# A change to a kernel

A Trainium2 kernel in Tile for eight cores. Each change is traced through the code before it is run; then its result is given, and at the end why.

## The inputs

From the reference program:

~~~python
kernel_name = 'mk_seq_postln_d1_jaxref_r8_7fd003'
~~~

The reference program's inputs, by name, type and shape, before any split over the cores:

~~~text
L0_attn_x: bfloat16 [8, 256, 128]
L0_ffn_wqkv: bfloat16 [2, 128, 1536]
L0_ffn_q_scale: bfloat16 [2, 64]
L0_ffn_k_scale: bfloat16 [2, 64]
L0_ffn_wo: bfloat16 [2, 512, 128]
L0_ffn_ln_g: bfloat16 [2, 128]
L0_ffn_ln_b: bfloat16 [2, 128]
L0_ffn_w1: bfloat16 [2, 128, 682]
L0_ffn_b1: bfloat16 [2, 682]
L0_ffn_w2: bfloat16 [2, 341, 128]
L0_ffn_b2: bfloat16 [2, 128]
~~~

## The kernel

This version passes the check below.

~~~python
import math
from contextlib import ExitStack
import ml_dtypes
import numpy as np
import concourse.bass as bass
from concourse import mybir
F32 = mybir.dt.float32
BF = mybir.dt.bfloat16
ALU = mybir.AluOpType
ACT = mybir.ActivationFunctionType
AX = mybir.AxisListType
NEG = -1.0e30
LN_EPS = 1e-5
SS_SCALE = float(2.0**20)
R_BACK = float(2.0**10)
R_CLIP = 1e12 / R_BACK
LN_EXP_SET = "natural_log_exp_and_others"
GELU_SET = "gelu_and_others"
CT1 = 136
def input_shard_spec():
    return {"L0_attn_x": (("core_a", "core_b", "hbm"), None, None)}
def _consts():
    p = np.arange(128)
    ident = np.eye(128, dtype=np.float32)
    m0 = np.where((p[None, :] <= p[:, None]) & (p[:, None] - p[None, :] <= 64), 0.0, NEG)
    m1 = np.full((128, 128), NEG)
    for q in range(64):
        for c in range(64):
            if c <= q:
                m1[q, c] = 0.0
                m1[64 + q, 64 + c] = 0.0
            if c >= q:
                m1[q, 64 + c] = 0.0
                m1[64 + q, c] = 0.0
    cen = ident - 1.0 / 128.0
    ones_mean = np.full((128, 128), 1.0 / 128.0)
    mask4 = np.zeros((128, 4))
    mask4[p, (p // 8) % 4] = 1.0
    ind = np.zeros((128, 2))
    ind[:64, 0] = 1.0
    ind[64:, 1] = 1.0
    one = np.ones((128, 2))
    itop, ibot = ident.copy(), ident.copy()
    itop[64:] = 0.0
    ibot[:64] = 0.0
    pack = [ident, mask4, ind, one, m0, m0.T, m1, m1.T, cen, ones_mean, itop, ibot]
    names = ["ident", "mask4", "ind", "one", "m0", "mt0", "m1", "mt1", "cen", "mean", "itop", "ibot"]
    offs, o = {}, 0
    for n, a in zip(names, pack):
        offs[n] = (o, a.shape[1])
        o += a.shape[1]
    arr = np.concatenate(pack, axis=1).astype(ml_dtypes.bfloat16)
    n = 256
    dh = 64
    half = np.arange(0, dh, 2, dtype=np.float64)
    inv = 1.0 / 10000.0 ** (half / dh)
    t = np.arange(n, dtype=np.float64)
    fr = t[:, None] * inv[None, :]
    base = (half + 0.4 * dh) / (1.4 * dh)
    sc = base[None, :] ** ((t - n // 2) / 32.0)[:, None]
    cos, sin = np.cos(fr), np.sin(fr)
    tab = np.zeros((2, 128, 2, 2, 64))
    for s, f in ((0, sc * 8.0), (1, 1.0 / sc)):
        f = f * R_BACK
        c2 = np.concatenate([cos * f, cos * f], axis=1)
        s2 = np.concatenate([sin * f, -sin * f], axis=1)
        tab[:, :, 0, s, :] = c2.reshape(2, 128, 64)
        tab[:, :, 1, s, :] = s2.reshape(2, 128, 64)
    tab = tab.transpose(1, 0, 2, 3, 4).reshape(128, 512).astype(np.float32)
    return arr, offs, tab
def kernel(tc, ins, outs):
    nc = tc.nc
    E = mybir.EngineType
    with ExitStack() as st:
        sb = st.enter_context(tc.tile_pool(name="sb", bufs=1))
        wk = st.enter_context(tc.tile_pool(name="wk", bufs=2))
        ps = st.enter_context(tc.tile_pool(name="ps", bufs=8, space=bass.MemoryType.PSUM))
        st.enter_context(tc.manual_schedule(engines={E.PE, E.Activation, E.DVE, E.Pool, E.SP}))
        every = sb.tile([128, 8, 2, 128], BF, name="every")
        cc = st.enter_context(tc.collective(replica_groups=[list(range(8))], shared_outs=[every[:]], sems=2))
        _body(tc, nc, sb, wk, ps, cc, every, ins, outs)
def _body(tc, nc, sb, wk, ps, cc, every, ins, outs):
    x_in = ins["L0_attn_x"]
    wqkv_in, wo_in = ins["L0_ffn_wqkv"], ins["L0_ffn_wo"]
    w1_in, w2_in = ins["L0_ffn_w1"], ins["L0_ffn_w2"]
    carr, offs, tabarr = _consts()
    cdram = nc.inline_tensor(carr, name="consts_bf")
    tdram = nc.inline_tensor(tabarr, name="rope_tab")
    def bank(shape, dt=F32):
        return ps.tile(shape, dt, name="bank")
    V, S, G, T = nc.vector, nc.scalar, nc.gpsimd, nc.tensor
    mm = T.matmul
    acc = dict(start=False, stop=True, skip_group_check=True)
    ct1 = sb.tile([128, CT1], BF, name="ct1")
    ct2 = sb.tile([128, carr.shape[1] - CT1], BF, name="ct2")
    xt = sb.tile([128, 2, 128], BF, name="xt")
    nc.scalar.dma_start(out=ct1[:], in_=cdram[:, 0:CT1])
    nc.sync.dma_start(out=xt[:], in_=x_in[0].rearrange("(p two) d -> p two d", two=2))
    S.preload_act_table_set(LN_EXP_SET)
    def C(n):
        o, w = offs[n]
        return ct1[:, o : o + w] if o < CT1 else ct2[:, o - CT1 : o - CT1 + w]
    ident = C("ident")
    W, WO, W1, W2 = [], [], [], []
    for l in range(2):
        W.append(sb.tile([128, 3, 8, 64], BF, name=f"wqkv{l}"))
        WO.append(sb.tile([128, 4, 128], BF, name=f"wo{l}"))
        W1.append(sb.tile([128, 2, 384], BF, name=f"w1_{l}"))
        W2.append(sb.tile([128, 3, 128], BF, name=f"w2_{l}"))
    tabf = sb.tile([128, 512], F32, name="tabf")
    qsk = sb.tile([128, 2, 2, 64], BF, name="qsk")
    lnr = sb.tile([128, 2, 2], BF, name="lnr")
    b1r = sb.tile([128, 2, 2, 3], BF, name="b1r")
    xv = sb.tile([128, 16, 9], BF, name="xv")
    H = [sb.tile([128, 257], BF, name=f"h{l}") for l in range(2)]
    OT = [sb.tile([128, 4, 257], BF, name=f"ot{l}") for l in range(2)]
    U = [sb.tile([128, 3, 257], BF, name=f"u{l}") for l in range(2)]
    epst = sb.tile([128, 1], F32, name="epst")
    mhalf = sb.tile([128, 1], F32, name="mhalf")
    G.memset(mhalf[:], -0.5)
    V.memset(epst[:], LN_EPS)
    G.memset(xv[:], 1.0)
    G.memset(H[0][:, 0:1], 0.0)
    G.memset(H[0][0:64, 256:257], 0.0)
    G.memset(b1r[64:128, :, 0, 2:3], 0.125)
    G.memset(b1r[64:128, :, 1, 2:3], 8.0)
    for l in range(2):
        G.memset(W1[l][:, :, 341:384], 0.0)
        G.memset(W2[l][:, 2, :], 0.0)
        G.memset(OT[l][:, :, 0:1], 0.0)
        G.memset(U[l][:, :, 0:1], 0.0)
    nc.sync.dma_start(out=tabf[:], in_=tdram[:, :])
    for s, nm in ((0, "L0_ffn_q_scale"), (1, "L0_ffn_k_scale")):
        nc.sync.dma_start(out=qsk[:, :, s, :], in_=ins[nm][:, :].unsqueeze(0).to_broadcast([128, 2, 64]))
    nc.sync.dma_start(out=W[0][:].rearrange("p s h d -> p (s h d)"), in_=wqkv_in[0])
    nc.sync.dma_start(out=ct2[:], in_=cdram[:, CT1:])
    for l in range(2):
        if l:
            nc.sync.dma_start(out=W[l][:].rearrange("p s h d -> p (s h d)"), in_=wqkv_in[l])
        for g in range(2):
            nc.sync.dma_start(
                out=WO[l][64 * g : 64 * g + 64, :, :],
                in_=wo_in[l, 256 * g : 256 * g + 256, :].rearrange("(i d) m -> d i m", d=64),
            )
        nc.sync.dma_start(out=W1[l][:, :, 0:341], in_=w1_in[l].rearrange("p (s c) -> p s c", s=2))
        if not l:
            for k, nm in enumerate(("L0_ffn_ln_g", "L0_ffn_ln_b")):
                nc.sync.dma_start(out=lnr[:, k, :], in_=ins[nm][:, :].rearrange("l p -> p l"))
            for k in range(4):
                b1 = ins["L0_ffn_b1"][k // 2, 341 * (k % 2) : 341 * (k % 2) + 341]
                nc.sync.dma_start(out=b1r[:, k // 2, k % 2, 0:2], in_=b1[0:256].rearrange("(c p) -> p c", p=128))
                nc.sync.dma_start(out=b1r[0:85, k // 2, k % 2, 2:3], in_=b1[256:341].unsqueeze(1))
        nc.sync.dma_start(out=W2[l][:, 0:2, :], in_=w2_in[l, 0:256, :].rearrange("(c p) m -> p c m", p=128))
        nc.sync.dma_start(out=W2[l][0:85, 2, :], in_=w2_in[l, 256:341, :])
        nc.sync.dma_start(out=W2[l][85:86, 2, :], in_=ins["L0_ffn_b2"][l : l + 1, :])
    junk = sb.tile([128, 512], BF, name="junk")
    V.memset(junk[:], 0.0)
    def warm(b, n, w):
        for _ in range(n):
            mm(b, junk[:, 0:128], junk[:, 0:w], start=True, stop=True)
    def ln_stats(src_ap, tag, rows=slice(0, 128)):
        stt = wk.tile([128, 6], F32, name="bst_" + tag)
        V.bn_stats(stt[rows], src_ap)
        mv = wk.tile([128, 2], F32, name="bmv_" + tag)
        V.bn_aggr(mv[rows], stt[rows])
        r = wk.tile([128, 1], F32, name="rs_" + tag)
        lv = wk.tile([128, 1], F32, name="lv_" + tag)
        S.activation(lv[rows], mv[rows, 1:2], ACT.Ln, bias=epst[rows])
        S.activation(r[rows], lv[rows], ACT.Exp, scale=-0.5)
        return mv, r
    def ln_apply(src_ap, out_ap, st, rows=slice(0, 128)):
        mv, r = st
        V.tensor_scalar(out_ap, src_ap, mv[rows, 0:1], r[rows], op0=ALU.subtract, op1=ALU.mult)
    lnc = sb.tile([128, 2], F32, name="lnc")
    RS, B1C = [None, None], [None, None]
    def prep_bias(l):
        pb = bank([128, 2, 3])
        for k in range(6):
            cs = slice(128 * (k % 3), 128 * (k % 3) + 128)
            mm(pb[:, k // 3, k % 3 : k % 3 + 1], W1[l][:, k // 3, cs], lnr[:, 1, l : l + 1], start=True, stop=True)
        b1c = sb.tile([128, 2, 3], BF, name=f"b1c{l}")
        V.tensor_tensor(b1c[:], pb[:], b1r[:, l], op=ALU.add)
        B1C[l] = b1c
    def prep_rs(l):
        rs = sb.tile([128, 8], F32, name=f"wors{l}")
        V.tensor_reduce(rs[:], WO[l][:].rearrange("p i (f m) -> p (i f) m", f=2), axis=AX.X, op=ALU.add)
        V.tensor_scalar(rs[:], rs[:], -1.0 / 128.0, None, op0=ALU.mult)
        RS[l] = rs
    x0 = sb.tile([128, 2, 128], BF, name="x0")
    xTs = sb.tile([128, 128], BF, name="xTs")
    xm4 = sb.tile([128, 4, 128], BF, name="xm4")
    pxT = [bank([128, 128]), bank([128, 128])]
    warm(pxT[0][:], 19, 128)
    for b in pxT:
        mm(b[:], xt[:, 0, :], ident, start=True, stop=True)
    lna = ln_stats(xt[:, 1, :], "a")
    S.activation(xTs[:], pxT[0][:], ACT.Copy)
    V.tensor_tensor(
        xm4[:],
        pxT[1][:].unsqueeze(1).to_broadcast([128, 4, 128]),
        C("mask4").unsqueeze(2).to_broadcast([128, 4, 128]),
        op=ALU.mult,
    )
    ln_apply(xt[:, 1, :], x0[:, 1, :], lna)
    S.activation(xv[:, :, 0:8], xt[:, 0, :].rearrange("p (h e) -> p h e", h=16), ACT.Copy)
    sc0 = 1.0 / math.sqrt(8.0)
    negm0 = sb.tile([128, 16], BF, name="negm0")
    P0 = sb.tile([128, 16, 64], BF, name="P0")
    sbk = []
    for rg in range(4):
        b = bank([128, 4, 64])
        sbk.append(b)
        if rg == 0:
            warm(b[:, 0:2, :], 8, 128)
        r = slice(32 * rg, 32 * rg + 32)
        for sg in range(2):
            c = slice(64 * sg, 64 * sg + 64)
            mm(b[c, :, :], xTs[r, c], xm4[r, :, c], start=True, stop=True, tile_position=(32 * rg, 64 * sg))
    po = bank([128, 16, 9])
    warm(po[:].rearrange("p h e -> p (h e)")[:, 0:128], 6, 128)
    for rg in range(4):
        V.tensor_reduce(negm0[:, 4 * rg : 4 * rg + 4], sbk[rg][:], axis=AX.X, op=ALU.max, negate=True)
    def s0_max(rg):
        for sg in range(2):
            c = slice(64 * sg, 64 * sg + 64)
            for j in range(4):
                k = 4 * rg + j
                mm(sbk[rg][c, j, :], negm0[c, k : k + 1].to_broadcast([64, 64]), ident[c, c], **acc)
        S.activation(P0[:, 4 * rg : 4 * rg + 4, :], sbk[rg][:], ACT.Exp, scale=sc0)
    def s0_pv(rg):
        for h in range(4 * rg, 4 * rg + 4):
            for sg in range(2):
                c = slice(64 * sg, 64 * sg + 64)
                mm(po[c, h, :], P0[c, h, :], xv[c, h, :], start=True, stop=True)
    s0_max(0)
    s0_max(1)
    for rg in range(4):
        if rg + 2 < 4:
            s0_max(rg + 2)
        s0_pv(rg)
    rd0 = sb.tile([128, 16], F32, name="rd0")
    V.reciprocal(rd0[:], po[:, :, 8])
    a0 = sb.tile([128, 16, 8], F32, name="a0")
    V.tensor_tensor(a0[:], po[:, :, 0:8], rd0[:].unsqueeze(2).to_broadcast([128, 16, 8]), op=ALU.mult)
    r0 = sb.tile([128, 128], F32, name="r0")
    V.tensor_tensor(r0[:], a0[:].rearrange("p h e -> p (h e)"), xt[:, 0, :], op=ALU.add)
    lnb = ln_stats(r0[:], "b")
    ln_apply(r0[:], x0[:, 0, :], lnb)
    pT0 = [bank([128, 2, 128]), bank([128, 2, 128])]
    warm(pT0[0][:, 0, :], 42, 128)
    for b in pT0:
        for par in (1, 0):
            mm(b[:, par, :], x0[:, par, :], ident, start=True, stop=True)
    pv = [b[:].rearrange("p r i -> p i r") for b in pT0]
    S.activation(H[0][0:64, 0:256].rearrange("p (i r) -> p i r", r=2), pv[0][0:64], ACT.Copy)
    V.tensor_copy(H[0][64:128, 1:257].rearrange("p (i r) -> p i r", r=2), pv[1][64:128])
    tab, WOC = [None] * 2, [None] * 2
    def prep_tab(l):
        tb = sb.tile([128, 2, 2, 8, 64], BF, name=f"tab{l}")
        tab[l] = tb
        for t in range(2):
            for ab in range(2):
                o = 128 * (2 * t + ab)
                G.tensor_tensor(
                    tb[:, t, ab].rearrange("p (i s) d -> p i (s d)", s=2),
                    tabf[:, o : o + 128].unsqueeze(1).to_broadcast([128, 4, 128]),
                    qsk[:, l, :, :].rearrange("p s d -> p (s d)").unsqueeze(1).to_broadcast([128, 4, 128]),
                    op=ALU.mult,
                )
    def prep_wo(l):
        woc = sb.tile([128, 4, 2, 128], BF, name=f"woc{l}")
        rsv = RS[l][:].rearrange("p (i f) -> p i f", f=2)
        for f in range(2):
            same = slice(64 * f, 64 * f + 64)
            other = slice(64 - 64 * f, 128 - 64 * f)
            sbc = rsv[:, :, f : f + 1].to_broadcast([128, 4, 64])
            G.tensor_tensor(woc[:, :, f, same], WO[l][:, :, same], sbc, op=ALU.add)
            G.tensor_copy(woc[:, :, f, other], sbc)
        WOC[l] = woc
    QK, VT, RAB = {}, {}, {}
    def qkv(l):
        Hl, Wl, tb = H[l], W[l], tab[l]
        hT = [Hl[:, 128 * t : 128 * t + 128] for t in range(2)]
        AB = [wk.tile([128, 2, 4, 2, 2, 64], BF, name="AB") for t in range(2)]
        rrs = [wk.tile([128, 16], F32, name=f"rr{t}") for t in range(2)]
        lns = [wk.tile([128, 16], F32, name=f"lns{t}") for t in range(2)]
        sqs, pss, pqk = {}, {}, {}
        def proj_t(t, g):
            pqT = bank([128, 4, 128])
            if (l, t, g) == (0, 0, 0):
                warm(pqT[:, 0, :], 4, 128)
            for c in range(4):
                s, h = c % 2, 4 * g + 2 * (c // 2)
                mm(pqT[:, c, :], Wl[:, s, h : h + 2, :].rearrange("p h d -> p (h d)"), hT[t], start=True, stop=True)
            sqs[t, g] = pqT
        def square(t, g):
            sq = wk.tile([128, 4, 128], BF, name=f"sq{g}")
            S.activation(sq[:], sqs[t, g][:], ACT.Square)
            sqs[t, g] = sq
        def values(t):
            pvv = bank([128, 512])
            mm(pvv[:], hT[t], Wl[:, 2, :, :], start=True, stop=True)
            v = wk.tile([128, 8, 64], BF, name=f"v{t}")
            VT[t] = v
            return v[:].rearrange("p h d -> p (h d)"), pvv[:]
        def proj(t, g):
            p = bank([128, 8, 64])
            mm(
                p[:].rearrange("p (h s) d -> p h s d", s=2),
                hT[t],
                Wl[:, 0:2, 4 * g : 4 * g + 4, :].rearrange("p s h d -> p h s d"),
                start=True,
                stop=True,
            )
            pqk[t, g] = p
        def sums(t, g):
            if t not in pss:
                pss[t] = bank([128, 16])
            for c in range(4):
                k = 8 * g + 4 * (c // 2) + c % 2
                mm(pss[t][:, k : k + 3 : 2], sqs[t, g][:, c, :], C("ind"), start=True, stop=True)
        def ln(t, ks):
            S.activation(lns[t][:, ks], pss[t][:, ks], ACT.Ln, scale=SS_SCALE)
        def ex(t, ks):
            S.activation(rrs[t][:, ks], lns[t][:, ks], ACT.Exp, scale=-0.5)
        def norm(t, g):
            qn = wk.tile([128, 8, 64], BF, name=f"qn{g}")
            r = rrs[t][:, 8 * g : 8 * g + 8].unsqueeze(2).to_broadcast([128, 8, 64])
            V.scalar_tensor_tensor(qn[:], r, R_CLIP, pqk[t, g][:], op0=ALU.min, op1=ALU.mult)
            pqk[t, g] = qn
        def rot(t, g, eng):
            qn = pqk[t, g]
            A = AB[t][:, 0, :, :, g, :].rearrange("p i s d -> p (i s) d")
            B = AB[t][:, 1, :, :, g, :].rearrange("p i s (f e) -> p (i s) f e", f=2)
            halves = lambda a: a.rearrange("p k (f e) -> p k f e", f=2)
            V.tensor_tensor(A, qn[:], tb[:, t, 0], op=ALU.mult)
            eng.tensor_tensor(B[:, :, ::-1, :], halves(qn[:]), halves(tb[:, t, 1]), op=ALU.mult)
        g0, g1 = slice(0, 8), slice(8, 16)
        proj_t(0, 0)
        proj_t(0, 1)
        square(0, 0)
        square(0, 1)
        yield
        va = values(0)
        V.tensor_copy(*va)
        proj(0, 0)
        sums(0, 0)
        ln(0, g0)
        ex(0, g0)
        proj_t(1, 0)
        sums(0, 1)
        ln(0, g1)
        ex(0, g1)
        proj_t(1, 1)
        square(1, 0)
        square(1, 1)
        proj(0, 1)
        vb = values(1)
        proj(1, 0)
        sums(1, 0)
        sums(1, 1)
        proj(1, 1)
        ln(1, slice(0, 16))
        ex(1, slice(0, 16))
        S.activation(*vb, ACT.Copy)
        vm = wk.tile([128, 8, 64], BF, name="vmix")
        VT["mix"] = vm
        G.tensor_copy(vm[64:128], VT[0][64:128])
        norm(0, 0)
        norm(0, 1)
        rot(0, 0, G)
        rot(0, 1, G)
        norm(1, 0)
        norm(1, 1)
        rot(1, 0, G)
        rot(1, 1, V)
        G.tensor_copy(vm[0:64], VT[1][0:64])
        RAB.update({0: AB[0], 1: AB[1]})
        yield
    def attention(l, t):
        c0 = 128 * t
        AB = RAB[t]
        v, vm = VT[t], VT["mix"]
        mS, mT = (C("m0"), C("mt0")) if t == 0 else (C("m1"), C("mt1"))
        pSs = []
        for g in range(2):
            pS = bank([128, 4, 128])
            mm(pS[:], ident, mS.unsqueeze(1).to_broadcast([128, 4, 128]), start=True, stop=True)
            pSs.append(pS)
        yield
        qk = wk.tile([128, 4, 2, 128], BF, name=f"qk{t}")
        QK[t] = qk
        prs = [bank([128, 2, 2, 128]) for _ in range(2)]
        for ab in range(2):
            for hf in range(2):
                for ii in range(2):
                    for s in range(2):
                        first = dict(start=True, stop=True) if ab + ii + s == 0 else acc
                        lhs = AB[:, ab, 2 * hf + ii, s].rearrange("p g d -> p (g d)")
                        mm(prs[hf][:, ii, s, :], lhs, ident, **first)
                if ab == 1:
                    S.activation(qk[:, 2 * hf : 2 * hf + 2, :, :], prs[hf][:], ACT.Copy)
            yield
        k0 = QK[0]
        negm = wk.tile([128, 8], BF, name="negm")
        grs = [slice(0, 64), slice(64, 128)]
        nk = 128 if t == 0 else 64
        for i in range(4):
            for g, gr in enumerate(grs):
                mm(pSs[g][:, i, 0:nk], qk[gr, i, 0, :], qk[gr, i, 1, 0:nk], **acc)
        for i in range(4):
            for g, gr in enumerate(grs):
                if t == 1:
                    mm(pSs[g][0:64, i, 64:128], qk[gr, i, 0, 0:64], k0[gr, i, 1, 64:128], **acc)
                    mm(pSs[g][64:128, i, 64:128], qk[gr, i, 0, 64:128], qk[gr, i, 1, 64:128], **acc)
        for g in range(2):
            pS = pSs[g]
            V.tensor_reduce(negm[:, 4 * g : 4 * g + 4], pS[:], axis=AX.X, op=ALU.max, negate=True)
        yield
        pSTs = []
        for g in range(2):
            pST = bank([128, 4, 128])
            mm(pST[:], ident, mT.unsqueeze(1).to_broadcast([128, 4, 128]), start=True, stop=True)
            pSTs.append(pST)
        for i in range(4):
            if t == 0:
                for g, gr in enumerate(grs):
                    mm(pSTs[g][:, i, :], qk[gr, i, 1, :], qk[gr, i, 0, :], **acc)
            else:
                for g, gr in enumerate(grs):
                    mm(pSTs[g][0:64, i, :], qk[gr, i, 1, 0:64], qk[gr, i, 0, :], **acc)
                    mm(pSTs[g][64:128, i, 0:64], k0[gr, i, 1, 64:128], qk[gr, i, 0, 0:64], **acc)
                for g, gr in enumerate(grs):
                    mm(pSTs[g][64:128, i, 64:128], qk[gr, i, 1, 64:128], qk[gr, i, 0, 64:128], **acc)
        yield
        PT = []
        for g in range(2):
            for i in range(4):
                k = 4 * g + i
                mm(pSTs[g][:, i, :], negm[:, k : k + 1].to_broadcast([128, 128]), ident, **acc)
            pt = wk.tile([128, 4, 128], BF, name=f"pt{g}")
            S.activation(pt[:], pSTs[g][:], ACT.Exp)
            PT.append(pt)
        yield
        pd = bank([128, 8])
        pn = bank([128, 4, 128])
        for g in range(2):
            for i in range(4):
                mm(pd[:, 4 * g + i : 4 * g + i + 1], PT[g][:, i, :], C("one")[:, 0:1], start=True, stop=True)
        for i in range(4):
            for g, gr in enumerate(grs):
                h = 4 * g + i
                if t == 0:
                    mm(pn[gr, i, :], v[:, h, :], PT[g][:, i, :], start=True, stop=True)
                else:
                    mm(pn[gr, i, 0:64], vm[:, h, :], PT[g][:, i, 0:64], start=True, stop=True)
            if t == 1:
                for g, gr in enumerate(grs):
                    h = 4 * g + i
                    mm(pn[gr, i, 64:128], v[:, h, :], PT[g][:, i, 64:128], start=True, stop=True)
        rd = wk.tile([128, 8], BF, name="rd")
        with nc.allow_low_precision(reason="softmax denominators multiply bf16 values"):
            V.reciprocal(rd[:], pd[:])
        nsb = wk.tile([128, 4, 128], BF, name="nsb")
        for k in range(2):
            S.activation(nsb[:, 2 * k : 2 * k + 2, :], pn[:, 2 * k : 2 * k + 2, :], ACT.Copy)
        yield
        pR = bank([128, 4, 128])
        for i in range(4):
            for g in range(2):
                k = 4 * g + i
                mm(pR[64 * g : 64 * g + 64, i, :], rd[:, k : k + 1].to_broadcast([128, 64]), ident, start=True, stop=True)
        for k in range(2):
            if k == 1 and t == 0:
                yield
            ks = slice(2 * k, 2 * k + 2)
            V.tensor_tensor(OT[l][:, ks, 1 + c0 : 129 + c0], nsb[:, ks], pR[:, ks], op=ALU.mult)
        yield
    def ffn(l, t, pv, prb):
        c0 = 128 * t
        ph = bank([128, 128])
        mm(ph[:], C("cen"), H[l][:, c0 : c0 + 128], start=True, stop=True)
        for i in range(4):
            if i == 2:
                yield
            for f in range(2):
                o = c0 + 1 - f
                mm(ph[:], WOC[l][:, i, f, :], OT[l][:, i, o : o + 128], **acc)
        xc = wk.tile([128, 128], BF, name="xc")
        sq = wk.tile([128, 128], BF, name="hsq")
        if t == 0:
            S.activation(sq[:], ph[:], ACT.Square)
            S.activation(xc[:], ph[:], ACT.Copy)
        else:
            V.tensor_copy(xc[:], ph[:])
            V.tensor_tensor(sq[:], xc[:], xc[:], op=ALU.mult)
        yield
        mm(pv[:, t : t + 1], sq[:], C("mean")[:, 0:1], start=True, stop=True)
        ve = wk.tile([128, 1], F32, name="hve")
        V.tensor_scalar(ve[:], pv[:, t : t + 1], LN_EPS, None, op0=ALU.add)
        r = wk.tile([128, 1], BF, name="hrs")
        G.tensor_tensor(r[:], ve[:], mhalf[:], op=ALU.pow)
        yield
        pgs = []
        for s in (1, 0):
            pp = bank([128, 3, 128])
            mm(pp[:], ident, B1C[l][:, s].unsqueeze(2).to_broadcast([128, 3, 128]), start=True, stop=True)
            pgs.append(pp)
        yield
        mm(prb[:, t, :], r[:].to_broadcast([128, 128]), ident, start=True, stop=True)
        hn = wk.tile([128, 128], BF, name="hn")
        V.scalar_tensor_tensor(hn[:], xc[:], lnc[:, l : l + 1], prb[:, t, :], op0=ALU.mult, op1=ALU.mult)
        yield
        for pp, s in zip(pgs, (1, 0)):
            for c in range(3):
                mm(pp[:, c, :], W1[l][:, s, 128 * c : 128 * c + 128], hn[:], **acc)
        yield
        gl = wk.tile([128, 3, 128], BF, name="gl")
        S.activation(gl[:], pgs[0][:], ACT.Gelu)
        V.tensor_tensor(U[l][:, :, 1 + c0 : 129 + c0], pgs[1][:], gl[:], op=ALU.mult)
        yield
    def next_a(l, t):
        c0 = 128 * t
        n = 128 + t
        ph = bank([128, 129])
        mm(ph[:, 0:n], ident, H[l][:, c0 : c0 + n], start=True, stop=True)
        for i in range(4):
            for f in range(2):
                rows = slice(64 * f, 64 * f + 64)
                o = c0 + 1 - f
                m = 128 + t * f
                mm(ph[rows, 0:m], WO[l][:, i, rows], OT[l][:, i, o : o + m], **acc)
        return ph
    def next_b(l, t, ph):
        c0 = 128 * t
        n = 128 + t
        for c in range(3):
            for f in range(2):
                rows = slice(64 * f, 64 * f + 64)
                o = c0 + 1 - f
                m = 128 + t * f
                mm(ph[rows, 0:m], W2[l][:, c, rows], U[l][:, c, o : o + m], **acc)
        V.tensor_copy(H[l + 1][:, c0 : c0 + n], ph[:, 0:n])
    mine = sb.tile([128, 2, 128], BF, name="mine")
    def final_a(l, t):
        pz = bank([128, 2, 128])
        rows = slice(64 * t, 64 * t + 64)
        for par in range(2):
            o = 128 * t + par
            ca, cb = slice(o, o + 127, 2), slice(o + 1, o + 128, 2)
            for k, hh in enumerate(H):
                mm(pz[rows, par, :], hh[:, ca], C("itop"), start=(par == 0 and k == 0), stop=True, skip_group_check=True)
                mm(pz[rows, par, :], hh[:, cb], C("ibot"), **acc)
            for i in range(4):
                mm(pz[rows, par, :], OT[1][:, i, cb], WO[1][:, i, :], **acc)
        return pz
    def final_b(t, pz):
        rows = slice(64 * t, 64 * t + 64)
        for par in range(2):
            o = 1 + 128 * t + par
            for k in range(3):
                mm(pz[rows, par, :], U[1][:, k, o : o + 127 : 2], W2[1][:, k, :], **acc)
        yield
        stt = wk.tile([128, 2, 6], F32, name="bst_z")
        mv = wk.tile([128, 2, 2], F32, name="bmv_z")
        for par in range(2):
            V.bn_stats(stt[rows, par, :], pz[rows, par, :])
        for par in range(2):
            V.bn_aggr(mv[rows, par, :], stt[rows, par, :])
        r = wk.tile([128, 2], F32, name="rs_z")
        lv = wk.tile([128, 2], F32, name="lv_z")
        S.activation(lv[rows], mv[rows, :, 1], ACT.Ln, bias=epst[rows])
        S.activation(r[rows], lv[rows], ACT.Exp, scale=-0.5)
        nmr = wk.tile([128, 1], F32, name="nmr_z")
        yield
        V.scalar_tensor_tensor(nmr[rows], mv[rows, 1, 0:1], -1.0, r[rows, 1:2], op0=ALU.mult, op1=ALU.mult)
        V.tensor_scalar(
            mine[rows, 0, :], pz[rows, 0, :], mv[rows, 0, 0:1], r[rows, 0:1], op0=ALU.subtract, op1=ALU.mult
        )
        S.activation(mine[rows, 1, :], pz[rows, 1, :], ACT.Identity, bias=nmr[rows], scale=r[rows, 1:2])
        cc.remote_dma_broadcast_einops(
            every[rows].rearrange("p r t d -> p r (t d)"),
            mine[rows].rearrange("p t d -> p (t d)"),
            remote_sem=cc.sems[t],
            repeat="R p f -> S p R f",
        )
        yield
    prep_tab(0)
    G.tensor_copy(lnc[:], lnr[:, 0])
    front = qkv(0)
    next(front)
    for l in range(2):
        na = next_a if l == 0 else final_a
        if l == 1:
            prep_rs(1)
        next(front)
        if l == 0:
            prep_rs(0)
        prep_wo(l)
        ga = [attention(l, 0), attention(l, 1)]
        def go(*order):
            for t in order:
                next(ga[t])
        go(0, 0, 0, 1)
        go(1, 0, 1)
        if l == 0:
            prep_bias(0)
            prep_bias(1)
            prep_tab(1)
        go(0, 1, 0, 1, 1)
        go(0)
        go(0, 1, 0)
        pv = bank([128, 2])
        prb = bank([128, 2, 128])
        fa = [ffn(l, t, pv, prb) for t in range(2)]
        def ff(*order):
            for t in order:
                next(fa[t])
        ff(0)
        go(1)
        ff(0)
        S.preload_act_table_set(GELU_SET)
        ff(1, 0, 1, 0, 0)
        ff(1, 1)
        ff(0)
        nx = [na(l, 0)]
        ff(1, 0, 1)
        if l == 0:
            next_b(l, 0, nx[0])
            nx.append(na(l, 1))
            ff(1)
            S.preload_act_table_set(LN_EXP_SET)
            front = qkv(1)
            next(front)
            next_b(l, 1, nx[1])
        else:
            fin = [final_b(0, nx[0])]
            next(fin[0])
            nx.append(na(l, 1))
            ff(1)
            S.preload_act_table_set(LN_EXP_SET)
            fin.append(final_b(1, nx[1]))
            for t in (0, 1, 0, 1, 1):
                next(fin[t])
    o = outs[0]
    for t in range(2):
        rows = slice(64 * t, 64 * t + 64)
        cc.wait_inc(cc.sems[t], 16, acquire=[every[rows]])
        eng = nc.sync if t == 0 else nc.scalar
        eng.dma_start(
            out=o[:, 128 * t : 128 * t + 128, :].rearrange("r (p two) d -> p r (two d)", two=2),
            in_=every[rows].rearrange("p r t d -> p r (t d)"),
        )
~~~

## The check

Each version is built for the chip and then run in the instruction-level simulator with its race detector on. The run must end, and the outputs must be finite and agree with the reference within bounds. A version can fail by a data race, a semaphore race, a deadlock, NaN or inf, wrong values, a read of memory that it has not written, or a refusal by the build. The simulator fills memory that was never written with NaN and refuses most reads of bytes that still belong to an earlier tile. Tile gives a tile its slot at its first write; tiles of one tag take their slots in the order in which the code first writes them, while other ready work may be reordered; a deadlock over slots is found when the kernel is built.

## Change 1, to the kernel above

~~~diff
--- before.py
+++ after.py
@@ -45,6 +45,9 @@
     ibot[:64] = 0.0
     pack = [ident, mask4, ind, one, m0, m0.T, m1, m1.T, cen, ones_mean, itop, ibot]
     names = ["ident", "mask4", "ind", "one", "m0", "mt0", "m1", "mt1", "cen", "mean", "itop", "ibot"]
+    for n, a in (("m0", m0), ("mt0", m0.T), ("m1", m1), ("mt1", m1.T)):
+        pack.append(np.concatenate([a[64:], a[:64]]))
+        names.append(n + "x")
     offs, o = {}, 0
     for n, a in zip(names, pack):
         offs[n] = (o, a.shape[1])
@@ -381,29 +384,35 @@
         c0 = 128 * t
         AB = RAB[t]
         v, vm = VT[t], VT["mix"]
-        mS, mT = (C("m0"), C("mt0")) if t == 0 else (C("m1"), C("mt1"))
-        pSs = []
-        for g in range(2):
-            pS = bank([128, 4, 128])
-            mm(pS[:], ident, mS.unsqueeze(1).to_broadcast([128, 4, 128]), start=True, stop=True)
-            pSs.append(pS)
+        grs = [slice(0, 64), slice(64, 128)]
+        def masked(name):
+            bs = [bank([128, 4, 128]) for _ in range(2)]
+            for c, cr in enumerate(grs):
+                for g, gr in enumerate(grs):
+                    m = C(name if c == g else name + "x")[gr]
+                    rhs = m.unsqueeze(1).to_broadcast([64, 4, 128])
+                    mm(bs[g][cr], ident[gr, gr], rhs, start=True, stop=True, tile_position=(64 * g, 64 * c))
+            return bs
+        pSs = masked(f"m{t}")
         yield
         qk = wk.tile([128, 4, 2, 128], BF, name=f"qk{t}")
         QK[t] = qk
         prs = [bank([128, 2, 2, 128]) for _ in range(2)]
         for ab in range(2):
-            for hf in range(2):
+            for sw in range(2):
                 for ii in range(2):
                     for s in range(2):
-                        first = dict(start=True, stop=True) if ab + ii + s == 0 else acc
-                        lhs = AB[:, ab, 2 * hf + ii, s].rearrange("p g d -> p (g d)")
-                        mm(prs[hf][:, ii, s, :], lhs, ident, **first)
-                if ab == 1:
+                        for r, rr in enumerate(grs):
+                            hf = r ^ sw
+                            first = dict(start=True, stop=True) if ab + sw + ii + s == 0 else acc
+                            lhs = AB[rr, ab, 2 * hf + ii, s].rearrange("p g d -> p (g d)")
+                            mm(prs[hf][:, ii, s, rr], lhs, ident[rr, rr], **first)
+            if ab == 1:
+                for hf in range(2):
                     S.activation(qk[:, 2 * hf : 2 * hf + 2, :, :], prs[hf][:], ACT.Copy)
             yield
         k0 = QK[0]
         negm = wk.tile([128, 8], BF, name="negm")
-        grs = [slice(0, 64), slice(64, 128)]
         nk = 128 if t == 0 else 64
         for i in range(4):
             for g, gr in enumerate(grs):
@@ -417,11 +426,8 @@
             pS = pSs[g]
             V.tensor_reduce(negm[:, 4 * g : 4 * g + 4], pS[:], axis=AX.X, op=ALU.max, negate=True)
         yield
-        pSTs = []
-        for g in range(2):
-            pST = bank([128, 4, 128])
-            mm(pST[:], ident, mT.unsqueeze(1).to_broadcast([128, 4, 128]), start=True, stop=True)
-            pSTs.append(pST)
+        pSTs = masked(f"mt{t}")
+        yield
         for i in range(4):
             if t == 0:
                 for g, gr in enumerate(grs):
@@ -434,10 +440,13 @@
                     mm(pSTs[g][64:128, i, 64:128], qk[gr, i, 1, 64:128], qk[gr, i, 0, 64:128], **acc)
         yield
         PT = []
+        for sw in range(2):
+            for i in range(4):
+                for r, rr in enumerate(grs):
+                    g = r ^ sw
+                    k = 4 * g + i
+                    mm(pSTs[g][:, i, rr], negm[rr, k : k + 1].to_broadcast([64, 128]), ident[rr, rr], **acc)
         for g in range(2):
-            for i in range(4):
-                k = 4 * g + i
-                mm(pSTs[g][:, i, :], negm[:, k : k + 1].to_broadcast([128, 128]), ident, **acc)
             pt = wk.tile([128, 4, 128], BF, name=f"pt{g}")
             S.activation(pt[:], pSTs[g][:], ACT.Exp)
             PT.append(pt)
@@ -591,8 +600,6 @@
     next(front)
     for l in range(2):
         na = next_a if l == 0 else final_a
-        if l == 1:
-            prep_rs(1)
         next(front)
         if l == 0:
             prep_rs(0)
@@ -601,14 +608,15 @@
         def go(*order):
             for t in order:
                 next(ga[t])
-        go(0, 0, 0, 1)
-        go(1, 0, 1)
+        go(0, 1, 0, 0, 1, 0, 1)
+        go(0, 1, 0, 1, 1, 0, 1)
+        if l == 0:
+            prep_tab(1)
+            prep_rs(1)
+        go(0)
         if l == 0:
             prep_bias(0)
             prep_bias(1)
-            prep_tab(1)
-        go(0, 1, 0, 1, 1)
-        go(0)
         go(0, 1, 0)
         pv = bank([128, 2])
         prb = bank([128, 2, 128])
@@ -620,11 +628,12 @@
         go(1)
         ff(0)
         S.preload_act_table_set(GELU_SET)
-        ff(1, 0, 1, 0, 0)
-        ff(1, 1)
-        ff(0)
+        ff(1, 0, 1, 0)
+        ff(1, 0)
+        ff(1, 0)
+        ff(1)
         nx = [na(l, 0)]
-        ff(1, 0, 1)
+        ff(0, 1)
         if l == 0:
             next_b(l, 0, nx[0])
             nx.append(na(l, 1))
~~~

### Trace

1. Hunks in order.
 - `_consts` appends four half-swapped masks, `m0x`, `mt0x`, `m1x`, `mt1x`. `ct2` and its DMA grow by 512 bf16 columns, 1 KiB per partition.
 - `attention` builds mask banks through `masked`, with 64-row matmuls and `tile_position`.
 - The transposes into `prs` become K=64, N=64 matmuls ordered by `sw`. Both copies move to the end of `ab == 1`.
 - `pSTs` comes from `masked(f"mt{t}")`, with one more `yield`.
 - The `negm` matmuls become K=64 and are all issued before the two Exp activations.
 - `prep_rs(1)`, `prep_tab(1)` and `prep_bias` move.
 - The `go` and `ff` orders change.

2. Do the names and offsets hold? The old widths 128+4+2+2 give 136 = `CT1`, so ct1 is unchanged. The new arrays come after `ibot`, so `C("m0x")` falls in ct2, whose width is `carr.shape[1] - CT1`. One DMA, `in_=cdram[:, CT1:]`, fills all of it. `n` and `a` are rebound later without harm. `masked("m0")` and `masked("mt1")` find "m0x" and "mt1x".

3. Are the mask values right? Take c=0, g=1: `m` is rows 64:128 of `m0x`, which are rows 0:64 of m0. `ident[64:128, 64:128]` passes them through to `bs[1][0:64]`, which needs mask rows 0:64. For c=g=1, rows 64:128 of m0 go to `bs[1][64:128]`. Position (64g, 64c) agrees with the operand start 64g and the output start 64c. Output is 4*128 = 512 fp32, one bank.

4. Does one `start=True` erase the other half? The Trainium skill's PSUM page says the clear covers the bank times the quadrants written. c=0 touches quadrants 0 and 1, c=1 touches 2 and 3. Every column's bit is set afterwards, so the score matmuls under `acc` add. Bank g is written only from row tile g, and the score matmuls use `qk[gr, ...]` into `pSs[g]`, the same row tile.

5. Transposes, first trip (ab=0, sw=0, ii=0, s=0). r=0 starts `prs[0]`, columns 0:64 of (0,0); r=1 starts `prs[1]`, columns 64:128. Each clears all four quadrants of its bank. The rest of sw=0 lands on clear bits and overwrites. At sw=1, r=0 gives hf=1 and fills columns 0:64 of `prs[1]`, also clear; r=1 fills 64:128 of `prs[0]`. `first` is false there because `sw` is in the sum. At ab=1 every bit is set, so B adds to A. All 512 columns are covered: 2 ii, 2 s, 2 halves of 64. Values hold.

6. Row-tile question: can two row tiles write one bank at once? Within a pair, r=0 and r=1 hit different banks. At the turn from sw=0 to sw=1, the issue is row 64 to `prs[1]`, then row 0 to `prs[1]`. The same happens from ab=0 to ab=1, since `go(0, 1, 0, 0, ...)` runs both for t=0 back to back: row 64 to `prs[0]`, then row 0 to `prs[0]`. The skill's PSUM page warns that different row tiles must not access one bank at the same time and leaves ordering to software.

7. How much overlap is possible there? The row-0 matmul after the turn uses the same row tile as the row-0 matmul before the pair's row-64 one. The TensorE page puts starts of disjoint tiles about 4 ns apart and says matmuls start and end in program order. Row 0 therefore becomes free shortly before row 64 finishes an equal N=64 stream. The remaining window is a few nanoseconds at most, provided weights are already loaded. No printed line closes it with a wait, so it stays open as a narrow hazard.

8. The `negm` loop: sw=0 writes `pSTs[r]` from row r, matching the preceding score matmuls. sw=1 swaps, with the same turn: row 64 to `pSTs[1]`, then row 0 to `pSTs[1]`. Values: stationary `negm[rr, k]` spread over 128 columns times `ident[rr, rr]` gives negm of each query in columns rr on every output partition. Both halves are added before Exp reads the bank.

9. Generator counts. t=0 has ten yields, t=1 nine. `go(0,1,0,0,1,0,1)` gives 4 and 3; `go(0,1,0,1,1,0,1)` gives 7 and 7; `go(0)` makes 8; `go(0,1,0)` makes 10 and 8; the later `go(1)` makes 9. No StopIteration. `k0 = QK[0]` for t=1 is read on its fourth call, after t=0's second call set it and its third filled it.

10. `ffn` has seven yields. t=0: two single calls, two in `ff(1,0,1,0)`, one in each `ff(1,0)`, one in `ff(0,1)`, total seven. t=1: 2+1+1+1+1, then the branch's `ff(1)`, seven. `next_b(l, 0, ...)` and `final_b(0, ...)` follow t=0's seventh call, which writes U for t=0.

11. Bank slots, eight. pSs for t=0 and t=1 take four, prs for t=0 makes six, prs for t=1 eight. pSTs for t=0 needs prs of t=0 released by Activation copies already issued. pSTs for t=1 needs two more, from pSs of t=0, reduced on Vector before, or prs of t=1. pd and pn follow released pSTs. In the ffn, pv, prb and two pairs of pgs make six when `na` takes a seventh; both ffn `ph` banks are read by then. `final_a(1, 1)` may reuse pgs of t=0, whose readers precede it. No release depends on a later PE instruction.

12. Moved work. `prep_rs(1)` writes `RS[1]` in l=0, and `prep_wo(1)` reads it in l=1. `prep_tab(1)` is issued before `qkv(1)`. `prep_bias` precedes the ffn's `B1C` reads; its `pb` bank is read on Vector at once. WO[1], qsk and W1 are awaited by tile dependencies. In each layer, Activation's Exp work in `attention` all precedes the GELU preload.

13. Forecast. Values, bits, slots, counts and names close. The riskiest new access is the `sw` turn, row 0 after row 64 into one bank. The closest line to closing it is `hf = r ^ sw`, which separates concurrent pairs, together with same-row-tile occupancy and in-order matmuls. A bank conflict there is possible within a few nanoseconds but not certain on every schedule. A pass is somewhat more likely, with B the main alternative.

Verdict before the run: it passes the check (chance of passing: 60 in 100).

### Result

The version failed with a data race.

~~~text
concourse.bass_interp.WorkerRaceCondition: Worker process crashed during simulation: 1 (exit code 1), 2 (exit code 1), 3 (exit code 1), 4 (exit code 1), 5 (exit code 1), 6 (exit code 1), 7 (exit code 1), 8 (exit code 1)
Worker 1 raised bass_rust.PsumBankConflict: PSUM bank conflict (core 0): PE WRITE(bank_512) and the earlier PE WRITE(bank_512) both use PSUM bank 7, partitions 0-31, and nothing orders them: the earlier instruction is PE instruction #422 and engine PE is only synchronized with PE instructions through #388. PSUM collision: two Tensor Engine matmuls from different row tiles (stationary operands at SBUF partitions 64 and 0, tiling mode 64x128) write the same PSUM bank quadrant (partitions 0-127 and 0-127) without ordering. The PE array runs different row tiles of one tiling mode concurrently; on  [cut]
Prior Instruction I-520 :  PE Matmult out=[dt.float32@bank_512_set+448:[[512, 128], [1, 64]]] in=[dt.bfloat16@ct1_109_set+8768:[[136, 64], [1, 64]], dt.bfloat16@AB_393_set+131968:[[2048, 64], [1, 128]]] start_tensor_calc=False stop_tensor_calc=True tile_size=(64, 128) tile_position=(64, 0) ldweights=False  layer=timed_kernel
Current Instruction I-521 :  PE Matmult out=[dt.float32@bank_512_set:[[512, 128], [1, 64]]] in=[dt.bfloat16@ct1_109_set:[[136, 64], [1, 64]], dt.bfloat16@AB_393_set+512:[[2048, 64], [1, 128]]] start_tensor_calc=False stop_tensor_calc=True tile_size=(64, 128) tile_position=(0, 0) ldweights=False  layer=timed_kernel
Prior Instruction Traceback:
File "kernel.py", line 84, in kernel
_body(tc, nc, sb, wk, ps, cc, every, ins, outs)
File "kernel.py", line 611, in _body
go(0, 1, 0, 0, 1, 0, 1)
File "kernel.py", line 610, in go
next(ga[t])
File "kernel.py", line 409, in attention
~~~

## Trying a fix

Step 6 found it: I-520, row tile 64, ends `sw == 0` in `prs[1]` (`bank_512`), and I-521, row tile 0, starts `sw == 1` there. The `negm` loop of step 8 has the same slip. Each bank needs one row tile, or full-row matmuls.

~~~diff
--- before.py
+++ after.py
@@ -398,17 +398,15 @@
         qk = wk.tile([128, 4, 2, 128], BF, name=f"qk{t}")
         QK[t] = qk
-        prs = [bank([128, 2, 2, 128]) for _ in range(2)]
+        prs = [bank([128, 4, 2, 64]) for _ in range(2)]
         for ab in range(2):
-            for sw in range(2):
-                for ii in range(2):
-                    for s in range(2):
-                        for r, rr in enumerate(grs):
-                            hf = r ^ sw
-                            first = dict(start=True, stop=True) if ab + sw + ii + s == 0 else acc
-                            lhs = AB[rr, ab, 2 * hf + ii, s].rearrange("p g d -> p (g d)")
-                            mm(prs[hf][:, ii, s, rr], lhs, ident[rr, rr], **first)
+            for i in range(4):
+                for s in range(2):
+                    for r, rr in enumerate(grs):
+                        first = dict(start=True, stop=True) if ab + i + s == 0 else acc
+                        lhs = AB[rr, ab, i, s].rearrange("p g d -> p (g d)")
+                        mm(prs[r][:, i, s, :], lhs, ident[rr, rr], **first)
             if ab == 1:
-                for hf in range(2):
-                    S.activation(qk[:, 2 * hf : 2 * hf + 2, :, :], prs[hf][:], ACT.Copy)
+                for r, rr in enumerate(grs):
+                    S.activation(qk[:, :, :, rr], prs[r][:], ACT.Copy)
             yield
         k0 = QK[0]
@@ -441,10 +439,8 @@
         yield
         PT = []
-        for sw in range(2):
+        for g in range(2):
             for i in range(4):
-                for r, rr in enumerate(grs):
-                    g = r ^ sw
-                    k = 4 * g + i
-                    mm(pSTs[g][:, i, rr], negm[rr, k : k + 1].to_broadcast([64, 128]), ident[rr, rr], **acc)
+                k = 4 * g + i
+                mm(pSTs[g][:, i, :], negm[:, k : k + 1].to_broadcast([128, 128]), ident, **acc)
         for g in range(2):
             pt = wk.tile([128, 4, 128], BF, name=f"pt{g}")
~~~

Each `prs[r]` now holds 4*2*64 = 512 fp32 and takes writes from row tile `r` alone; the copies put it in columns `rr` of `qk`. The `negm` matmuls use all 128 rows, the form that passed before the change. Bank and yield counts stay the same. The remaining risk is a hidden fault in the new `go` and `ff` orders or in the move from 64x64 mask tiles to 64x128 score tiles. Chance of passing: 86 in 100.

The patched version passed the check.

The run confirms that the reported pair is gone and that the new `go` and `ff` orders hold in the simulator; the patched version was not run on a chip. The first hunk cures the fault and keeps 64-row transposes. The second gives up the 64-row `negm` matmuls, and no run tested it alone. "Each bank needs one row tile, or full-row matmuls" is too narrow: a wait between the two row tiles would also order them.

## Why change 1 failed

The rule comes from the Trainium skill's PSUM page and the message: different row tiles of one tiling mode must not write one bank quadrant at the same time, and software must order them. Before the change the transposes and the `negm` matmuls used all 128 rows, and bank g got its score matmuls from row tile g. For unordered pairs the page measured error 1004 from 4 fp32 columns per matmul, and silently wrong sums at 1-2.

The trace in hindsight. Step 7 went wrong. Step 6 had found the pair and the rule; step 7 then reduced it to "a few nanoseconds at most" by assuming that the row-0 tile is held by an earlier matmul until row 64 nearly ends. Starts about 4 ns apart and ends in program order do not keep the two writes apart, and the PSUM page leaves the ordering to software. The check asks whether the accesses are ordered, not how long they overlap. Step 13 then named `hf = r ^ sw` as the line closest to closing the hazard, though it is the line that causes it.

Step 8 noted the same turn in the `negm` loop and passed over it. That second fault is likely real but was never reported, since the simulation stopped earlier; the patched version does not have it.

To carry over. When a matmul is split into K=64 halves, list for each PSUM bank quadrant which row tiles write it; two row tiles of one tiling mode with no wait or explicit drain between them is already the failure, however short the overlap looks.
